# A change to a kernel

A Trainium2 kernel in raw Bass. Each change is traced through the code before it is run; then its result is given, and at the end why.

## The inputs

From the reference program:

~~~python
kernel_name = 'mk_perceiver_d2_seqx_r2_d7f2dc'
~~~

The reference program's inputs, by name, type and shape:

~~~text
x: float32 [1, 512, 512]
ctx_1024: float32 [1, 8192, 512]
mask_S2_ik0: int32 [8192]
L0_xattn_qkv_w: float32 [1536, 512]
L0_xattn_proj_w: float32 [512, 512]
L0_xattn_proj_b: float32 [512]
L0_attn_sin: float32 [2048, 32]
L0_attn_cos: float32 [2048, 32]
L0_attn_decay: float32 [16, 2, 1]
L0_attn_Wq: float32 [512, 512]
L0_attn_Wv: float32 [512, 512]
L0_attn_Wo: float32 [512, 512]
L0_attn_Wg: float32 [512, 512]
L0_attn_ln_g: float32 [512]
L0_attn_ln_b: float32 [512]
L0_ffn_w_gate: float32 [1536, 512]
L0_ffn_w_up: float32 [1536, 512]
L0_ffn_w_down: float32 [512, 1536]
L1_xattn_Wq: float32 [512, 512]
L1_xattn_Wkv: float32 [64, 512]
L1_xattn_Wc: float32 [512, 512]
L1_attn_W_in: float32 [2320, 512]
L1_attn_conv_w: float32 [1280, 4]
L1_attn_conv_b: float32 [1280]
L1_attn_dt_bias: float32 [16]
L1_attn_A_log: float32 [16]
L1_attn_D: float32 [16]
L1_attn_norm_w: float32 [1024]
L1_attn_W_out: float32 [512, 1024]
L1_ffn_w1: float32 [2048, 512]
L1_ffn_conv_w: float32 [2048, 1, 3]
L1_ffn_conv_b: float32 [2048]
L1_ffn_w2: float32 [512, 2048]
~~~

## The kernel

This version passes the check below. Parts that the changes do not touch are left out, as marked.

~~~python
from contextlib import ExitStack
import concourse.bass as bass
from concourse import mybir
F32 = mybir.dt.float32
F16 = mybir.dt.float16
BF16 = mybir.dt.bfloat16
I32 = mybir.dt.int32
U32 = mybir.dt.uint32
ALU = mybir.AluOpType
ACT = mybir.ActivationFunctionType
AX = mybir.AxisListType
RMAX = bass.bass_isa.ReduceOp.max
RADD = bass.bass_isa.ReduceOp.add
P = 128
D = 512
DT = D // P
N = 512
NT = N // P
M = 8192
MT = M // P
CH = 4
NCH = MT // CH
PAIRS = NCH // 2
EPS = 1e-5
ROUND = 12582912.0
FF0 = 1536
F0T = FF0 // P
QB = 32
ATT_H = 16
DH = D // ATT_H
SSM_H = 16
SSM_P = 64
SSM_I = SSM_H * SSM_P
SSM_N = 128
CONV = SSM_I + 2 * SSM_N
CVT = CONV // P
IT = SSM_I // P
PROJ = 2 * SSM_I + 2 * SSM_N + SSM_H
FF1 = 2048
F1T = FF1 // P
QP = PROJ // 4
W_UP = 64.0
NEG = -1e30
Q_SCALE = float(D // 8) ** -0.5
def layout(v, np):
    def arr(name):
        return np.asarray(v[name])
    def blocks32(w):
        o, i = w.shape
        return w.reshape(o // QB, QB, i // P, P // QB, QB).transpose(3, 1, 2, 0, 4).reshape(P, (i // P) * o)
    def columns(x):
        return x.reshape(-1, P).T
# ... lines 53 to 56 left out
    out = {
# ... lines 58 to 70 left out
        "Wk1T": np.tile(wkv[:DH].T, (1, P // DH)), "Wv1T": np.tile(wkv[DH:].T, (1, P // DH)),
# ... lines 72 to 82 left out
def perceiver_kernel(nc, a, out):
    ctx = ExitStack()
    with ctx:
        def sb(name, shape, dt):
            return ctx.enter_context(nc.sbuf_tensor(name, shape, dt))
        def sem(name):
            return ctx.enter_context(nc.semaphore(name))
        X = sb("X", [P, NT, D], F32)
        XN = sb("XN", [P, NT, D], F32)
        XT = sb("XT", [P, DT, N], F32)
        IDENT = sb("IDENT", [P, P], F32)
        ONES = sb("ONES", [P, P], F32)
        MEANW = sb("MEANW", [P, P], F32)
        UPPER = sb("UPPER", [P, P], F32)
        IDENTB = sb("IDENTB", [P, P], BF16)
        FUTUREB = sb("FUTUREB", [P, P], BF16)
        ZROW = sb("ZROW", [1, D], F16)
        MASKI = sb("MASKI", [P, MT], I32)
        MASK = sb("MASK", [P, MT], F32)
        W_RECIP = sb("W_RECIP", [P, 8], F32)
        W_MEAN = sb("W_MEAN", [P, 2], F32)
        MASKC = sb("MASKC", [P, 2, CH], F32)
        EPSC = sb("EPSC", [P, 1], F32)
        STATS = sb("STATS", [P, NT, 6], F32)
        MV = sb("MV", [P, NT, 2], F32)
        STD = sb("STD", [P, NT], F32)
        RSTD = sb("RSTD", [P, NT], F32)
        COLS = sb("COLS", [P, 64], F32)
        SM = sb("SM", [P, 64], F32)
        arena = sb("arena", [P, 178 * 256], F32)
        PS = ctx.enter_context(nc.psum_tensor("PS", [P, 8, 512], F32))
# ... lines 114 to 126 left out
        K = 1024
        def marks(*names):
            return {name: n + 1 for n, name in enumerate(names)}
        PE_MARK = marks("s0_close", "s0_den", "s1_mean", "s1_var", "s4_dt_psum", "s4_sums", "s5_row_psum", "s5_mag_psum", "s5_scale_psum")
        DVE_MARK = marks("s0_mask", "s1_rstd", "w_scale", "s3_memidx", "s4_dtb", "s4_dta", "s4_sums_read", "s4_la", "s5_xinv", "s5_row", "s5_scale",
                          "s5_out_scale")
        ACT_MARK = marks("s1_std", "s3_mks_hi", "s4_softplus", "s4_ela", "s4_rms")
        POOL_MARK = marks("s0_primed", "const_ready", "s1_wall", "s3_primed", "s3_iota", "s3_ones", "s4_pad", "s4_wout", "s5_pad")
# ... lines 135 to 137 left out
        pool_marks = sem("pool_marks")
# ... lines 139 to 156 left out
        def settle(eng):
            eng.sem_inc(settled, 1)
        def norm_tile(dve, stage, t):
            n = NT * stage + t + 1
            dve.bn_stats(STATS[:, t, :], X[:, t, :]).then_inc(ln_stats, 1)
            dve.wait_ge(ln_stats, n)
            dve.bn_aggr(MV[:, t, :], STATS[:, t, :]).then_inc(ln_var, 1)
            dve.wait_ge(ln_std, n)
            dve.reciprocal(RSTD[:, t:t + 1], STD[:, t:t + 1]).then_inc(ln_rstd, 1)
            dve.wait_ge(ln_rstd, n)
            return dve.tensor_scalar(XN[:, t, :], X[:, t, :], MV[:, t, 0:1], RSTD[:, t:t + 1],
                                     ALU.subtract, ALU.mult)
        def norm_act(act, stage):
            for t in range(NT):
                act.wait_ge(ln_var, NT * stage + t + 1)
                act.activation(STD[:, t:t + 1], MV[:, t, 1:2], ACT.Sqrt, bias=EPSC[:, 0:1]).then_inc(ln_std, 1)
        def add_tile(dve, stage, t, scale=None):
            dve.wait_ge(out_psum, NT * stage + t + 1)
            if scale is None:
                ins = dve.tensor_tensor(X[:, t, :], PS[:, 4 + t, :], X[:, t, :], ALU.add)
            else:
                ins = dve.scalar_tensor_tensor(out=X[:, t, :], in0=PS[:, 4 + t, :], scalar=scale, in1=X[:, t, :],
                                               op0=ALU.mult, op1=ALU.add)
            ins.then_inc(x_done, 1)
            dve.wait_ge(x_done, NT * stage + t + 1)
        def turn_tile(pe, stage, t):
            pe.wait_ge(ln_xn, NT * stage + t + 1)
            for c in range(DT):
                ins = pe.transpose(PS[:, c, t * P:(t + 1) * P], XN[:, t, c * P:(c + 1) * P], IDENT[:, :])
                if t == NT - 1:
                    ins.then_inc(xt_psum, 1)
        def keep_warm(pe, bank, rounds):
            with pe.Fori(0, rounds):
                for _ in range(8):
                    pe.matmul(PS[:, bank, 0:P], IDENT[:, :], ONES[:, :], start=True, stop=True)
        def matmul_split(pe, out, weights, moving, c, n):
            (w_hi, w_lo), (m_hi, m_lo) = weights, moving
            pe.matmul(out, w_hi, m_hi, start=(c == 0), stop=False)
            pe.matmul(out, w_hi, m_lo, start=False, stop=False)
            return pe.matmul(out, w_lo, m_hi, start=False, stop=(c == n - 1))
        def transpose_x_act(act, stage):
            for c in range(DT):
                act.wait_ge(xt_psum, DT * stage + c + 1)
                act.copy(XT[:, c, :], PS[:, c, :]).then_inc(xt_ready, 1)
        class Order:
            def __init__(self, eng, s):
                self.eng, self.s, self.n = eng, s, 0
            def __call__(self, ins):
                self.n += 1
                ins.then_inc(self.s, 1)
                self.eng.wait_ge(self.s, self.n)
            def note(self, ins):
                self.n += 1
                ins.then_inc(self.s, 1)
            def wait(self):
                self.eng.wait_ge(self.s, self.n)
        XT_HI = XT[:, 0:2, :].rearrange("p a b -> p (a b)").bitcast(F16).rearrange("p (c n) -> p c n", c=DT)
        XT_LO = XT[:, 2:4, :].rearrange("p a b -> p (a b)").bitcast(F16).rearrange("p (c n) -> p c n", c=DT)
        def split_x_act(act, stage):
            for c in range(DT):
                act.wait_ge(xt_psum, DT * stage + c + 1)
                act.copy(XT_HI[:, c, :], PS[:, c, :]).then_inc(xt_hi, 1)
        def split_x_dve(dve, before):
            for c in range(DT):
                dve.wait_ge(xt_hi, DT * before + c + 1)
                dve.tensor_tensor(XT_LO[:, c, :], PS[:, c, :], XT_HI[:, c, :], ALU.subtract).then_inc(xt_ready, 1)
        ST = view(0, [MT, N])
        CR = view(128 * K, [2, CH, 512])
        CHI = view(144 * K, [2, CH, 512], F16)
        CLO = view(152 * K, [2, CH, 512], F16)
        QHI = view(160 * K, [DT, N], F16)
        QLO = view(164 * K, [DT, N], F16)
        PHI = view(160 * K, [CH, N], F16)
        PLO = view(172 * K, [CH, N], F16)
        PSUMS = view(164 * K, [N])
        RUNMAX = view(168 * K, [N])
        COLMAX = view(170 * K, [N])
        WQ = view(0, [DT, D])
        WK = view(8 * K, [DT, D])
        WQK = view(16 * K, [DT, D])
        PROJT = XN
        WVT = XT
        O = view(0, [NT, D])
        Z = view(8 * K, [DT, D])
        BIAS = view(16 * K, [D])
# ... lines 242 to 268 left out
        BANKS = 8
        AHEAD_SPLIT = 2
        AHEAD_TILES = CH + 1
        AHEAD_BANK = BANKS
# ... lines 273 to 505 left out
        RW = view(18 * K, [4, DT, D])
        STATE = view(50 * K, [DT, N])
        SQ = STATE
        Y = view(58 * K, [DT, N])
        GATE = view(66 * K, [DT, N])
        RSTDB = view(74 * K, [N])
        WABS = view(0, [2, 2048])
        LAM, LNG, LNB = SM[:, 0:DT], SM[:, DT:2 * DT], SM[:, 2 * DT:3 * DT]
# ... lines 514 to 521 left out
        def s1_loads(sp):
            for n, name in enumerate(("WvT", "WqT", "WgT", "WoT")):
                sp.dma_start(RW[:, n], a[name].rearrange("(t p) c -> p t c", p=P)).then_inc(w_in[1], 16)
            for dst, name in ((LAM, "lam"), (LNG, "lng"), (LNB, "lnb")):
                sp.dma_start(dst, a[name]).then_inc(w_in[1], 16)
        def s1_pool(pool, link):
            scale_pieces(pool, 0, 9)
            pool.wait_ge(s1_abs, 8)
            pool.partition_all_reduce(COLS[:, 56:64], COLS[:, 48:56], P, RADD).then_inc(pool_marks, 1)
# ... lines 531 to 618 left out
        UP = view(0, [F0T, N])
        GT = view(24 * K, [F0T, N])
        SG = view(48 * K, [F0T, N])
        PIECE = FF0
        PIECES = 3 * F0T * D // PIECE
        FRAW = view(76 * K, [4, PIECE])
        NBLK = PIECE // QB
        BSC = view(100 * K, [PIECES, NBLK])
        BRC = view(102 * K + 512, [PIECES, NBLK])
        SPLIT = 8
        FW_HI = view(106 * K, [SPLIT, PIECE], F16)
        FW_LO = view(130 * K, [SPLIT, PIECE], F16)
        FWP = view(154 * K, [PIECES - SPLIT, PIECE])
        GU_HI = view(106 * K, [2, DT, FF0], F16)
        GU_LO = view(130 * K, [2, DT, FF0], F16)
        DNW = view(154 * K, [F0T, D])
        TILE_MAG = SM[:, 40:64].rearrange("p (a b) -> p a b", a=2)
        SLICES = 3
        PER = F0T // SLICES
        AM = COLS[:, 8:13]
        AR = COLS[:, 16:21]
        SC = COLS[:, 24:29]
        RC = COLS[:, 32:37]
# ... lines 642 to 663 left out
        def s2_loads(sp):
            for p in range(PIECES):
                if p >= 4:
                    sp.wait_ge(s2_w, p - 3)
                sp.dma_start(FRAW[:, p % 4, :], a["ffnB"][p]).then_inc(s2_raw[p % 4], 16)
# ... lines 669 to 688 left out
        def piece_low(pool, p):
            pool.wait_ge(s2_w_hi, p + 1)
            pool.tensor_tensor(FW_LO[:, p, :], FWP[:, p % 2, :], FW_HI[:, p, :], ALU.subtract).then_inc(s2_w_lo, 1)
        def scale_pieces(pool, start, end):
            for p in range(start, end):
                w = FRAW[:, p % 4, :].rearrange("p (k s) -> p k s", s=QB)
                pool.wait_ge(s2_brc, p + 1)
                pool.tensor_tensor(w, w, BRC[:, p, :].unsqueeze(2).to_broadcast([P, NBLK, QB]),
                                   ALU.mult).then_inc(s2_scaled, 1)
                if 3 <= p < SPLIT + 3:
                    piece_low(pool, p - 3)
        def add_round(act, p):
            act.wait_ge(s2_scaled, p + 1)
            act.activation(FRAW[:, p % 4, :], FRAW[:, p % 4, :], ACT.Copy, bias=ROUND).then_inc(s2_rounded, 1)
            if 2 <= p < SPLIT + 2:
                act.wait_ge(s2_w, p - 1)
                act.activation(FW_HI[:, p - 2, :], FWP[:, p % 2, :], ACT.Copy).then_inc(s2_w_hi, 1)
        def tiles(v, k):
            return v[:, k * PER:(k + 1) * PER, :]
        def s2_pool(pool, link):
            for n in range(4):
                if n == 1:
                    scale_pieces(pool, 9, PIECES)
                pool.wait_ge(s2_mag, n + 1)
                pool.partition_all_reduce(AR[:, n:n + 1], AM[:, n:n + 1], P, RMAX).then_inc(s2_all, 1)
            pool.wait_ge(s2_scale, 4)
            for k in range(SLICES):
                link(pool.tensor_scalar(tiles(UP, k), tiles(UP, k), RC[:, 3:4], ROUND, ALU.mult, ALU.add))
                pool.tensor_scalar(tiles(UP, k), tiles(UP, k), -ROUND, SC[:, 3:4], ALU.add, ALU.mult).then_inc(s2_up_q, 1)
            pool.wait_ge(s2_mag, 5)
            pool.partition_all_reduce(AR[:, 4:5], AM[:, 4:5], P, RMAX).then_inc(s2_all, 1)
        def take_up(act, start, end):
            for g in range(start, end):
                act.wait_ge(s2_up_psum, g + 1)
                act.activation(UP[:, g, :], PS[:, (F0T + g) % 8, :], ACT.Copy, scale=1.0 / W_UP).then_inc(s2_up, 1)
# ... lines 724 to 750 left out
        def s2_dve(dve, link):
            def scale_of(n, last=None):
                dve.wait_ge(s2_all, n + 1)
                if last is not None:
                    link(dve.tensor_scalar(AR[:, n:n + 1], AR[:, n:n + 1], SC[:, last:last + 1], None, ALU.mult))
                link(dve.tensor_scalar(SC[:, n:n + 1], AR[:, n:n + 1], 1.0 / 32767.0, 1e-12, ALU.mult, ALU.max))
                if last is None:
                    dve.reciprocal(RC[:, n:n + 1], SC[:, n:n + 1]).then_inc(s2_scale, 1)
                else:
                    link(dve.reciprocal(RC[:, n:n + 1], SC[:, n:n + 1]))
                    dve.tensor_scalar(RC[:, n:n + 1], RC[:, n:n + 1], SC[:, last:last + 1], None,
                                      ALU.mult).then_inc(s2_scale, 1)
                dve.wait_ge(s2_scale, n + 1)
            dve.wait_ge(s2_tmag, NT)
            dve.tensor_reduce(AM[:, 0:1], TILE_MAG[:, 0, 0:NT], AX.X, ALU.max).then_inc(s2_mag, 1)
            scale_of(0)
            link(dve.tensor_scalar(XN[:, :, :], XN[:, :, :], RC[:, 0:1], ROUND, ALU.mult, ALU.add))
            for t in range(NT):
                dve.tensor_scalar(XN[:, t, :], XN[:, t, :], ROUND, SC[:, 0:1], ALU.subtract, ALU.mult).then_inc(ln_xn, 1)
            split_x_dve(dve, 0)
            def tile_magnitude(n, v, g, copied):
                dve.wait_ge(copied, g + 1)
                dve.tensor_reduce(TILE_MAG[:, n, g:g + 1], v[:, g, :], AX.X, ALU.max,
                                  apply_absolute_value=True).then_inc(s2_tmag, 1)
# ... lines 775 to 778 left out
            dve.wait_ge(s2_tmag, NT + F0T)
            dve.tensor_reduce(AM[:, 1:2], TILE_MAG[:, 0, :], AX.X, ALU.max).then_inc(s2_mag, 1)
            scale_of(1)
            for k in range(SLICES):
# ... lines 783 to 797 left out
            dve.wait_ge(s2_tmag, NT + F0T + 8 + SLICES)
            dve.tensor_reduce(AM[:, 2:3], TILE_MAG[:, 0, 0:SLICES], AX.X, ALU.max).then_inc(s2_mag, 1)
            scale_of(2)
            for g in range(8, F0T):
                tile_magnitude(1, UP, g, s2_up)
            dve.wait_ge(s2_tmag, NT + 2 * F0T + SLICES)
            dve.tensor_reduce(AM[:, 3:4], TILE_MAG[:, 1, :], AX.X, ALU.max).then_inc(s2_mag, 1)
            scale_of(3)
            for k in range(SLICES):
# ... lines 807 to 812 left out
            dve.wait_ge(s2_tmag, NT + 2 * F0T + 2 * SLICES)
            dve.tensor_reduce(AM[:, 4:5], TILE_MAG[:, 1, 0:SLICES], AX.X, ALU.max).then_inc(s2_mag, 1)
            scale_of(4, last=2)
            for k in range(SLICES):
# ... lines 817 to 851 left out
        W12B = view(53 * K, [8, 2048], BF16)
        WQ1 = view(86 * K, [DT, D])
        WK1 = view(94 * K, [DT, P])
        WV1 = view(96 * K, [DT, P])
# ... lines 856 to 859 left out
        QHI3 = view(138 * K, [DT, N], F16)
        QLO3 = view(142 * K, [DT, N], F16)
        QST = view(37 * K, [ATT_H, N], F16)
        SHIFT = view(146 * K, [DT, 2, N], F16)
        TRAW = view(154 * K, [2048])
        TMID = view(162 * K, [2048])
        TOP8 = view(170 * K, [2, NT, 8])
        IDX8 = view(171 * K, [2, NT, 8], U32)
        TOPV = view(172 * K, [NCH, NT])
        TOPI = view(172 * K + 512, [NCH, NT])
        FROM_END = view(173 * K, [NCH, NT], I32)
        FROM_ENDF = view(173 * K + 512, [NCH, NT])
        BEST = view(174 * K, [NT])
        MEMIDX = view(174 * K + 64, [NT], U32)
        NMAX = view(174 * K + 512, [DT, NT, 4])
        MEM = view(154 * K, [NT, D])
        MEMT = view(162 * K, [DT, N])
        MKS = view(170 * K, [N], F16)
        MVAL = view(171 * K, [NT, DH])
        PT = view(106 * K, [16, N])
        ATTT = view(138 * K, [DT, N])
        DEN = view(154 * K, [N])
        WINH = view(0, [4 * DT, QP], F16)
        WINL = view(18 * K + 512, [4 * DT, QP], F16)
        WINRAW = [XN[:, 2 * b:2 * b + 2, :].rearrange("p a b -> p (a b)")[:, 0:QP] for b in range(2)]
        UNITS = NT * ATT_H
        GROUPS = DT
        PAIRS_G = 2 * NT
        ENTRIES = GROUPS * (PAIRS_G + 1)
        MSHIFT = 64.0
        LAG = 4
        s3_clip = sem("s3_clip")
        s3_whole = sem("s3_whole")
        s3_tern = sem("s3_tern")
# ... lines 894 to 897 left out
        s3_piece = sem("s3_piece")
        s3_q_psum = sem("s3_q_psum")
        s3_q_hi = sem("s3_q_hi")
        s3_q_lo = sem("s3_q_lo")
        s3_qst = sem("s3_qst")
# ... lines 903 to 905 left out
        s3_scores = sem("s3_scores")
        s3_max = sem("s3_max")
        s3_idx = sem("s3_idx")
# ... lines 909 to 911 left out
        s3_kv_psum = sem("s3_kv_psum")
        s3_kv = sem("s3_kv")
        s3_entry = sem("s3_entry")
        s3_taken = [sem("s3_taken_even"), sem("s3_taken_odd")]
        s3_row_hi = sem("s3_row_hi")
        s3_logits = sem("s3_logits")
        s3_p = sem("s3_p")
        s3_pv = sem("s3_pv")
        s3_den = sem("s3_den")
        s3_attt = sem("s3_attt")
        def s3_sp(sp):
            sp.wait_ge(s2_w, PIECES)
            sp.dma_start(WQ1, a["Wq1T"].rearrange("(t p) c -> p t c", p=P)).then_inc(w_in[3], 16)
            sp.dma_start(WK1, a["Wk1T"].rearrange("(t p) c -> p t c", p=P)).then_inc(w_in[3], 16)
            sp.dma_start(WV1, a["Wv1T"].rearrange("(t p) c -> p t c", p=P)).then_inc(w_in[3], 16)
            sp.dma_start(WC1, a["Wc1T"].rearrange("(t p) c -> p t c", p=P)).then_inc(w_in[3], 16)
            sp.wait_ge(pool_marks, POOL_MARK["s3_primed"])
            sp.wait_ge(s2_up_psum, F0T)
            with sp.Fori(0, PAIRS) as i:
# ... lines 931 to 935 left out
                for b in range(2):
                    sp.wait_ge(s3_win_lo, i * 2 + b + 1)
                    sp.dma_start(WINRAW[b], a["WinT"][i * 2 + b]).then_inc(s3_win[b], 16)
                sp.wait_ge(s3_clip, i + 1)
                sp.dma_start(TRAW, a["w12"][i]).then_inc(s3_piece, 16)
            for g in range(GROUPS):
                e = shift_entry(g)
                sp.wait_ge(s3_taken[e % 2], e // 2 + 1)
                for r in range(2):
                    sp.dma_start(QST[96 + r:97 + r, 4 * g:4 * g + 4, :], SHIFT[0:4, g, r, :]).then_inc(s3_qst, 16)
            sp.wait_ge(s3_logits, UNITS)
            s4_loads(sp)
        def shift_entry(g):
            return g * (PAIRS_G + 1) + PAIRS_G
        def s3_pool(pool, link):
# ... lines 951 to 958 left out
            with pool.Fori(0, PAIRS) as i:
                for b in range(2):
                    c = i * 2 + b
                    pool.wait_ge(s3_chunk[b], i * 16 + 16)
                    pool.wait_ge(s3_scores, c * CH + 1)
                    settle(pool)
                    pool.tensor_scalar(CHI3[:, b], CR3[:, b], 1.0, 0.0, ALU.mult, ALU.add).then_inc(s3_hi, 1)
                    pool.wait_ge(s3_hi, c + 1 + AHEAD_SPLIT)
                    pool.tensor_tensor(CLO3[:, b], CR3[:, b], CHI3[:, b], ALU.subtract).then_inc(s3_lo, 1)
                    pool.wait_ge(s3_win_hi, c + 1)
                    pool.tensor_tensor(WINL[:, c, :], WINRAW[b], WINH[:, c, :], ALU.subtract).then_inc(s3_win_lo, 1)
            pool.wait_ge(x_done, NT * 3)
            pool.iota(FROM_END, pattern=[[-CH * P, NCH], [0, NT]], base=M, channel_multiplier=0).then_inc(pool_marks, 1)
            pool.wait_ge(s3_tern, 8)
            pool.wait_ge(pool_marks, POOL_MARK["s3_iota"])
            pool.memset(MKS[96:98, :], MSHIFT).then_inc(pool_marks, 1)
            pool.wait_ge(dve_marks, DVE_MARK["s3_memidx"])
            for t in range(NT):
                pool.indirect_dma_start(out=MEM[:, t, :], out_offset=None, in_=a["ctx"],
                                        in_offset=bass.IndirectOffsetOnAxis(ap=MEMIDX[:, t:t + 1], axis=0)
                                        ).then_inc(s3_mem, 16)
        def s3_act(act, link):
            transpose_x_act(act, 3)
            for e in range(DT):
                act.wait_ge(s3_q_psum, e + 1)
                act.copy(QHI3[:, e, :], PS[:, 4 + e, :]).then_inc(s3_q_hi, 1)
            act.wait_ge(s3_q_hi, DT)
            act.wait_ge(s3_q_lo, DT)
            stacked = QST.rearrange("p (g j) n -> p j g n", j=4)
            for r, part in enumerate((QHI3, QLO3, QHI3)):
                for j in range(4):
                    act.dma_start(stacked[r * DH:(r + 1) * DH, j], part[j * DH:(j + 1) * DH, :, :]).then_inc(s3_qst, 16)
            with act.Fori(0, PAIRS) as i:
                for b in range(2):
                    c = i * 2 + b
                    act.wait_ge(s3_win[b], i * 16 + 16)
                    act.activation(WINRAW[b], WINRAW[b], ACT.Copy, scale=W_UP).then_inc(s3_win_up, 1)
                    act.wait_ge(s3_win_up, c + 1)
                    act.activation(WINH[:, c, :], WINRAW[b], ACT.Copy).then_inc(s3_win_hi, 1)
            for c in range(DT):
                act.wait_ge(s3_memt_psum, c + 1)
                act.copy(MEMT[:, c, :], PS[:, c, :]).then_inc(s3_memt, 1)
            act.wait_ge(s3_kv_psum, 1)
            act.activation(MKS[0:96, :], PS[0:96, 4, :], ACT.Copy, scale=float(DH) ** -0.5).then_inc(act_marks, 1)
            def shift_hi(g):
                e = shift_entry(g)
                act.wait_ge(s3_entry, e + 1)
                act.activation(SHIFT[0:4, g, 0, :], PS[0:4, 2 * (e % 2), :], ACT.Copy,
                               scale=1.0 / MSHIFT).then_inc(s3_row_hi, 1)
            shift_hi(0)
            for n in range(UNITS):
                act.wait_ge(s3_logits, n + 1)
                if n >= 16:
                    act.wait_ge(s3_pv, n // 4 - 3)
                act.activation(PT[:, n % 16, :], PS[:, 4 + n % 2, :], ACT.Exp).then_inc(s3_p, 1)
                if n % 16 == 10 and n // 16 < GROUPS - 1:
                    shift_hi(n // 16 + 1)
            norm_act(act, 4)
        def s3_dve(dve, link):
            for e in range(DT):
                dve.wait_ge(s3_q_hi, e + 1)
                dve.tensor_tensor(QLO3[:, e, :], PS[:, 4 + e, :], QHI3[:, e, :], ALU.subtract).then_inc(s3_q_lo, 1)
            with dve.Fori(0, PAIRS) as i:
                for b in range(2):
                    c = i * 2 + b
                    for t in range(NT):
                        dve.wait_ge(s3_scores, c * CH + t + 1 + AHEAD_TILES)
                        settle(dve)
                        dve.max(TOP8[:, b, t, :], PS[:, b * CH + t, :]).then_inc(s3_max, 1)
                    for t in range(NT):
                        dve.wait_ge(s3_max, c * CH + t + 1)
                        settle(dve)
                        dve.max_index(IDX8[:, b, t, :], TOP8[:, b, t, :], PS[:, b * CH + t, :]).then_inc(s3_idx, 1)
                    dve.tensor_copy(TOPV[:, c, :], TOP8[:, b, :, 0])
                    dve.wait_ge(s3_idx, c * CH + CH + AHEAD_BANK)
                    dve.tensor_copy(TOPI[:, c, :], IDX8[:, b, :, 0])
                dve.wait_ge(s3_piece, i * 16 + 16)
                dve.tensor_scalar(TMID, TRAW, W_RECIP[:, bass.ds(i, 1)], 1.0, ALU.mult, ALU.min).then_inc(s3_clip, 1)
                dve.wait_ge(s3_clip, i + 2)
                dve.tensor_scalar(TMID, TMID, -1.0, ROUND, ALU.max, ALU.add).then_inc(s3_whole, 1)
                dve.wait_ge(s3_whole, i + 1)
                dve.tensor_scalar(W12B[:, i, :], TMID, ROUND, None, ALU.subtract).then_inc(s3_tern, 1)
            dve.wait_ge(pool_marks, POOL_MARK["s3_iota"])
            link(dve.tensor_copy(FROM_ENDF, FROM_END))
            link(dve.tensor_reduce(BEST, TOPV.rearrange("p c t -> p t c"), AX.X, ALU.max))
            link(dve.tensor_tensor(TOPI, FROM_ENDF, TOPI, ALU.subtract))
            link(dve.tensor_tensor(TOPV, TOPV, BEST.unsqueeze(1).to_broadcast([P, NCH, NT]), ALU.is_equal))
            link(dve.tensor_tensor(TOPI, TOPI, TOPV, ALU.mult))
            link(dve.tensor_reduce(BEST, TOPI.rearrange("p c t -> p t c"), AX.X, ALU.max))
            dve.tensor_scalar(MEMIDX, BEST, -1.0, float(M), ALU.mult, ALU.add).then_inc(dve_marks, 1)
            dve.wait_ge(s3_kv_psum, 2)
            dve.wait_ge(act_marks, ACT_MARK["s3_mks_hi"])
            dve.scalar_tensor_tensor(out=MKS[64:96, :], in0=PS[64:96, 4, :], scalar=float(DH) ** -0.5,
                                     in1=MKS[64:96, :], op0=ALU.mult, op1=ALU.subtract).then_inc(s3_kv, 1)
            dve.tensor_copy(MVAL, PS[:, 5, 0:NT * DH].rearrange("p (a b) -> p a b", a=NT)).then_inc(s3_kv, 1)
            def take_max(e):
                g, i = e // (PAIRS_G + 1), e % (PAIRS_G + 1)
                dve.wait_ge(s3_entry, e + 1)
                bank = 2 * (e % 2)
                dve.tensor_reduce(NMAX[:, g, i // 2, 2 * (i % 2):2 * (i % 2) + 2], PS[:, bank:bank + 2, :], AX.X, ALU.max,
                                  negate=True).then_inc(s3_taken[e % 2], 1)
            def shift_lo(g):
                e = shift_entry(g)
                dve.wait_ge(s3_row_hi, g + 1)
                dve.scalar_tensor_tensor(out=SHIFT[0:4, g, 1, :], in0=PS[0:4, 2 * (e % 2), :], scalar=1.0 / MSHIFT,
                                         in1=SHIFT[0:4, g, 0, :], op0=ALU.mult, op1=ALU.subtract
                                         ).then_inc(s3_taken[e % 2], 1)
            def weighted(g):
                dve.wait_ge(s3_pv, 4 * g + 4)
                dve.reciprocal(DEN, PS[:, 7, :]).then_inc(s3_den, 1)
                dve.wait_ge(s3_den, g + 1)
                dve.tensor_tensor(ATTT[:, g, :], PS[:, 6, :], DEN, ALU.mult).then_inc(s3_attt, 1)
            for e in range(ENTRIES):
                g, i = e // (PAIRS_G + 1), e % (PAIRS_G + 1)
                if i < PAIRS_G:
                    take_max(e)
                    if g and i == 0:
                        shift_lo(g - 1)
                    if g >= 2 and i == 5:
                        weighted(g - 2)
            shift_lo(GROUPS - 1)
            for g in range(GROUPS - 2, GROUPS):
# ... lines 1081 to 1084 left out
        def s3_pe(pe):
            pe.wait_ge(w_in[3], 64)
            for e in range(DT):
# ... lines 1088 to 1092 left out
                ins.then_inc(s3_q_psum, 1)
            pe.wait_ge(s3_q_lo, DT)
            with pe.Fori(0, PAIRS) as i:
                for b in range(2):
# ... lines 1097 to 1099 left out
                    for t in range(NT):
                        pe.wait_ge(s3_idx, c * CH + t + 1)
                        bank = PS[:, b * CH + t, :]
                        cols = slice(t * P, (t + 1) * P)
                        for e in range(DT):
                            pe.matmul(bank, QHI3[:, e, cols], CHI3[:, b, e, :], start=(e == 0), stop=False)
                            pe.matmul(bank, QHI3[:, e, cols], CLO3[:, b, e, :], start=False, stop=False)
                            ins = pe.matmul(bank, QLO3[:, e, cols], CHI3[:, b, e, :], start=False,
                                            stop=(e == DT - 1))
                        ins.then_inc(s3_scores, 1)
            pe.wait_ge(s3_idx, MT + AHEAD_BANK)
            keep_warm(pe, 7, 6)
            pe.wait_ge(s3_mem, 16 * NT)
# ... lines 1113 to 1117 left out
            for c in range(DT):
                ins = pe.matmul(PS[:, 4, :], WK1[:, c, :], MEMT[:, c, :], start=(c == 0), stop=(c == DT - 1))
            ins.then_inc(s3_kv_psum, 1)
            for t in range(NT):
                for c in range(DT):
                    ins = pe.matmul(PS[:, 5, t * DH:(t + 1) * DH], MEMT[:, c, t * P:(t + 1) * P], WV1[:, c, 0:DH],
                                    start=(c == 0), stop=(c == DT - 1))
            ins.then_inc(s3_kv_psum, 1)
            pe.wait_ge(s3_kv, 2)
            pe.wait_ge(s3_qst, 12 * 16)
            pe.wait_ge(pool_marks, POOL_MARK["s3_ones"])
            def entry(e):
                g, i = e // (PAIRS_G + 1), e % (PAIRS_G + 1)
                bank = 2 * (e % 2)
                if e >= 2:
                    pe.wait_ge(s3_taken[e % 2], e // 2)
                if i < PAIRS_G:
                    t, pair = i // 2, i % 2
                    for k in range(2):
                        h = 4 * g + 2 * pair + k
                        ins = pe.matmul(PS[:, bank + k, :], QST[0:96, h, t * P:(t + 1) * P], MKS[0:96, :],
                                        start=True, stop=True)
                else:
                    pe.wait_ge(s3_taken[(e - 1) % 2], (e - 1) // 2 + 1)
                    for t in range(NT):
                        ins = pe.matmul(PS[0:4, bank, t * P:(t + 1) * P], NMAX[:, g, t, :], IDENT[:, :],
                                        start=True, stop=True)
                ins.then_inc(s3_entry, 1)
            def shifted(n):
                g, m, j = n // 16, (n // 4) % 4, n % 4
                if n % 16 == 0:
                    pe.wait_ge(s3_qst, 12 * 16 + 32 * (g + 1))
                if n >= 2:
                    pe.wait_ge(s3_p, n - 1)
                pe.matmul(PS[:, 4 + n % 2, :], MKS[0:98, m * P:(m + 1) * P], QST[0:98, 4 * g + j, :],
                          start=True, stop=True).then_inc(s3_logits, 1)
            def weigh(b):
                g, m = b // 4, b % 4
                pe.wait_ge(s3_p, 4 * b + 4)
                if m == 0 and g:
                    pe.wait_ge(s3_attt, g)
                for bank in (6, 7):
                    for j in range(4):
                        left = MVAL[:, m, :] if bank == 6 else ONES[:, 0:DH]
                        ins = pe.matmul(PS[DH * j:DH * (j + 1), bank, :], left, PT[:, (4 * b + j) % 16, :],
                                        start=(m == 0), stop=(m == NT - 1))
                ins.then_inc(s3_pv, 1)
            first = PAIRS_G + 1 + 4
            steps = (0, 2, 4, 6, 9, 10, 12, 14, 15)
            for e in range(first):
                entry(e)
            for n in range(UNITS + LAG):
                if n < UNITS:
                    shifted(n)
                    if n % 16 in steps:
                        e = first + 9 * (n // 16) + steps.index(n % 16)
                        if e < ENTRIES:
                            entry(e)
                if n >= LAG and (n - LAG) % 4 == 3:
                    weigh((n - LAG) // 4)
            pe.wait_ge(s3_attt, DT)
            for t in range(NT):
                for c in range(DT):
# ... lines 1181 to 1186 left out
        WIN_HI = view(0, [DT, PROJ], F16)
        WIN_LO = view(18 * K + 512, [DT, PROJ], F16)
        WOUT = view(37 * K, [IT, D])
        XBC = view(85 * K, [CVT, N + 3])
        CV = view(106 * K, [CVT, N])
        ZG = view(127 * K, [NT, SSM_I])
        YS = view(143 * K, [NT, SSM_I])
        DTX = view(85 * K, [SSM_I + SSM_P])
        WDTX = view(90 * K, [SSM_I])
        DECAY = view(94 * K, [SSM_H, P])
        BNAT = view(163 * K, [P])
        HS = view(102 * K, [SSM_I])
        TMP = view(159 * K, [SSM_I])
        YT_HI = view(106 * K, [IT, N], F16)
        YT_LO = view(114 * K, [IT, N], F16)
        WOUT_HI = view(0, [IT, D], F16)
        WOUT_LO = view(8 * K, [IT, D], F16)
        SMALL = 164 * K
        CONVW = view(SMALL, [CVT, 4])
        CONVB = view(SMALL + 256, [CVT])
        DTB = view(SMALL + 512, [SSM_H])
        ALOG = view(SMALL + 768, [SSM_H])
        SSMD = view(SMALL + 1024, [SSM_H])
        NORMW = view(SMALL + 1280, [IT])
        DTV = view(SMALL + 1536, [NT, SSM_H])
        DTA = view(SMALL + 1792, [NT, SSM_H])
        DTVA = view(SMALL + 1536, [2 * NT, SSM_H])
        SUMS = view(SMALL + 3584, [2, NT, SSM_H])
        DTE = view(SMALL + 2048, [NT, SSM_H])
        LA = view(SMALL + 4096, [3, NT, SSM_H])
        ELA = view(SMALL + 5120, [3, NT, SSM_H])
        NLA = view(SMALL + 2304, [NT, SSM_H])
        MS = view(SMALL + 3072, [NT])
        RMS = view(SMALL + 3328, [NT])
# ... lines 1221 to 1244 left out
        def heads(v, n=SSM_H):
            return v.rearrange("p (h c) -> p h c", h=n)
        def s4_loads(sp):
            sp.dma_start(WOUT, a["WoutT"].rearrange("(t p) c -> p t c", p=P)).then_inc(w_in[4], 16)
        def s4_sp(sp):
            sp.wait_ge(x_done, NT * 4)
            for dst, name in ((CONVW, "convw"), (CONVB, "convb"), (NORMW, "normw")):
                sp.dma_start(dst, a[name]).then_inc(small_in, 16)
            for dst, name in ((DTB, "dtb"), (ALOG, "alog"), (SSMD, "ssmd")):
                sp.dma_start(dst, a[name].partition_broadcast(P)).then_inc(small_in, 16)
        def s4_pool(pool, link):
            pool.wait_ge(x_done, NT * 4)
            pool.memset(XBC[:, :, 0:3], 0.0).then_inc(pool_marks, 1)
            pool.wait_ge(act_marks, ACT_MARK["s4_ela"])
            for q in range(NT):
# ... lines 1260 to 1324 left out
        def s4_dve(dve, link):
# ... lines 1326 to 1328 left out
            dve.scalar_tensor_tensor(out=DTV, in0=PS[:, 6, :].rearrange("p (t c) -> p t c", t=NT)[:, :, P - SSM_H:],
                                     scalar=1.0 / W_UP, in1=DTB.unsqueeze(1).to_broadcast([P, NT, SSM_H]),
                                     op0=ALU.mult, op1=ALU.add).then_inc(dve_marks, 1)
            dve.wait_ge(act_marks, ACT_MARK["s4_softplus"])
            link(dve.scalar_tensor_tensor(out=DTV, in0=DTV, scalar=0.0, in1=DTE, op0=ALU.max, op1=ALU.add))
            link(dve.tensor_scalar(ALOG, ALOG, -1.0, None, ALU.mult))
            dve.tensor_tensor(DTA, DTV, ALOG.unsqueeze(1).to_broadcast([P, NT, SSM_H]), ALU.mult).then_inc(dve_marks, 1)
            dve.wait_ge(pool_marks, POOL_MARK["s4_pad"])
            for g in range(CVT):
                dve.wait_ge(s4_conv_in, g + 1)
# ... lines 1339 to 1497 left out
        XQT = view(85 * K, [DT, N], BF16)
        HT = view(89 * K, [F1T, N + 2])
        CO = view(122 * K, [F1T, N])
        HQ = view(154 * K, [F1T, N], BF16)
        ROWSC = view(170 * K, [N])
        AMX = view(172 * K, [N])
        FCW = view(0, [F1T, 3])
        FCB = view(1 * K, [F1T])
        HABS = view(2 * K, [4, N])
        TAP1 = view(10 * K, [2, N])
        XCL = COLS[:, 0:4]
        XSC = COLS[:, 4:8]
        XINV = COLS[:, 8:12]
        HCL = COLS[:, 12:16]
        HSC = COLS[:, 16:20]
        OSC = COLS[:, 20:24]
# ... lines 1514 to 1523 left out
        def s5_sp(sp):
            sp.wait_ge(x_done, NT * 5)
            sp.dma_start(FCW, a["fconvw"]).then_inc(small_in, 16)
            sp.dma_start(FCB, a["fconvb"]).then_inc(small_in, 16)
# ... lines 1528 to 1563 left out
        def quantise_row_tile(dve, link, t):
            link(norm_tile(dve, 5, t))
            link(dve.tensor_reduce(XCL[:, t:t + 1], XN[:, t, :], AX.X, ALU.max, apply_absolute_value=True))
            link(dve.tensor_scalar(XCL[:, t:t + 1], XCL[:, t:t + 1], 1e-5, None, ALU.max))
            link(dve.reciprocal(XSC[:, t:t + 1], XCL[:, t:t + 1]))
            link(dve.tensor_scalar(XSC[:, t:t + 1], XSC[:, t:t + 1], 127.0, None, ALU.mult))
            link(dve.tensor_scalar(XN[:, t, :], XN[:, t, :], XSC[:, t:t + 1], ROUND, ALU.mult, ALU.add))
            dve.tensor_scalar(XN[:, t, :], XN[:, t, :], ROUND, None, ALU.subtract).then_inc(ln_xn, 1)
# ... lines 1572 to 1642 left out
        def _(sp):
            for part in (s0_sp, s3_sp, s4_sp, s5_sp):
                part(sp)
            sp.wait_ge(x_done, NT * 6)
            sp.dma_start(out.rearrange("(t p) c -> p t c", p=P), X[:, :, :]).then_inc(out_done, 16)
            sp.wait_ge(out_done, 16)
        @block.gpsimd
        def _(pool):
            link = Order(pool, pool_order)
            setup_pool(pool, link)
            for part in (s0_pool, s1_pool, s2_pool, s3_pool, s4_pool, s5_pool):
                part(pool, link)
        @block.scalar
        def _(act):
            link = Order(act, act_order)
            act.wait_ge(pool_marks, POOL_MARK["const_ready"])
            for part in (s0_act, s1_act, s2_act, s3_act, s4_act, s5_act):
                part(act, link)
        @block.vector
        def _(dve):
            link = Order(dve, dve_order)
            dve.wait_ge(x_in, 16)
            dve.wait_ge(pool_marks, POOL_MARK["const_ready"])
            for part in (s0_dve, s1_dve, s2_dve, s3_dve, s4_dve, s5_dve):
                part(dve, link)
        @block.tensor
        def _(pe):
            pe.wait_ge(pool_marks, POOL_MARK["const_ready"])
            for part in (s0_pe, s1_pe, s2_pe, s3_pe, s4_pe, s5_pe):
                part(pe)
def kernel(**inputs):
# ... lines 1674 to 1679 left out
    for name, value in layout(inputs, np).items():
        value = np.ascontiguousarray(value)
        arrays[f"in_{name}"] = value
        aps[name] = nc.dram_tensor(f"in_{name}", value.shape, mb.dt.from_np(value.dtype), kind="ExternalInput").ap()
    out = nc.dram_tensor("out_latents", (N, D), F32, kind="ExternalOutput").ap()
# ... lines 1685 to 1688 left out
~~~

## The check

Each version is built for the chip and then run in the instruction-level simulator with its race detector on. The run must end, and the outputs must be finite and agree with the reference within bounds. A version can fail by a data race, a semaphore race, a deadlock, NaN or inf, wrong values, a read of memory that it has not written, or a refusal by the build. The simulator fills memory that was never written with NaN and refuses most reads of bytes that still belong to an earlier tile.

## Change 1, to the kernel above

~~~diff
--- before.py
+++ after.py
@@ -940,8 +940,11 @@
                 sp.dma_start(TRAW, a["w12"][i]).then_inc(s3_piece, 16)
             for g in range(GROUPS):
                 e = shift_entry(g)
-                sp.wait_ge(s3_taken[e % 2], e // 2 + 1)
                 for r in range(2):
+                    if r == 0:
+                        sp.wait_ge(s3_row_hi, g + 1)
+                    else:
+                        sp.wait_ge(s3_taken[e % 2], e // 2 + 1)
                     sp.dma_start(QST[96 + r:97 + r, 4 * g:4 * g + 4, :], SHIFT[0:4, g, r, :]).then_inc(s3_qst, 16)
             sp.wait_ge(s3_logits, UNITS)
             s4_loads(sp)
@@ -982,12 +985,6 @@
             for e in range(DT):
                 act.wait_ge(s3_q_psum, e + 1)
                 act.copy(QHI3[:, e, :], PS[:, 4 + e, :]).then_inc(s3_q_hi, 1)
-            act.wait_ge(s3_q_hi, DT)
-            act.wait_ge(s3_q_lo, DT)
-            stacked = QST.rearrange("p (g j) n -> p j g n", j=4)
-            for r, part in enumerate((QHI3, QLO3, QHI3)):
-                for j in range(4):
-                    act.dma_start(stacked[r * DH:(r + 1) * DH, j], part[j * DH:(j + 1) * DH, :, :]).then_inc(s3_qst, 16)
             with act.Fori(0, PAIRS) as i:
                 for b in range(2):
                     c = i * 2 + b
@@ -995,6 +992,12 @@
                     act.activation(WINRAW[b], WINRAW[b], ACT.Copy, scale=W_UP).then_inc(s3_win_up, 1)
                     act.wait_ge(s3_win_up, c + 1)
                     act.activation(WINH[:, c, :], WINRAW[b], ACT.Copy).then_inc(s3_win_hi, 1)
+            act.wait_ge(s3_q_hi, DT)
+            act.wait_ge(s3_q_lo, DT)
+            stacked = QST.rearrange("p (g j) n -> p j g n", j=4)
+            for r, part in enumerate((QHI3, QLO3, QHI3)):
+                for j in range(4):
+                    act.dma_start(stacked[r * DH:(r + 1) * DH, j], part[j * DH:(j + 1) * DH, :, :]).then_inc(s3_qst, 16)
             for c in range(DT):
                 act.wait_ge(s3_memt_psum, c + 1)
                 act.copy(MEMT[:, c, :], PS[:, c, :]).then_inc(s3_memt, 1)
@@ -1021,23 +1024,27 @@
             with dve.Fori(0, PAIRS) as i:
                 for b in range(2):
                     c = i * 2 + b
-                    for t in range(NT):
-                        dve.wait_ge(s3_scores, c * CH + t + 1 + AHEAD_TILES)
-                        settle(dve)
-                        dve.max(TOP8[:, b, t, :], PS[:, b * CH + t, :]).then_inc(s3_max, 1)
-                    for t in range(NT):
-                        dve.wait_ge(s3_max, c * CH + t + 1)
-                        settle(dve)
-                        dve.max_index(IDX8[:, b, t, :], TOP8[:, b, t, :], PS[:, b * CH + t, :]).then_inc(s3_idx, 1)
+                    for t in range(NT + 1):
+                        if t < NT:
+                            dve.wait_ge(s3_scores, c * CH + t + 1 + AHEAD_TILES)
+                            settle(dve)
+                            dve.max(TOP8[:, b, t, :], PS[:, b * CH + t, :]).then_inc(s3_max, 1)
+                        if t:
+                            dve.wait_ge(s3_max, c * CH + t)
+                            settle(dve)
+                            dve.max_index(IDX8[:, b, t - 1, :], TOP8[:, b, t - 1, :],
+                                          PS[:, b * CH + t - 1, :]).then_inc(s3_idx, 1)
                     dve.tensor_copy(TOPV[:, c, :], TOP8[:, b, :, 0])
                     dve.wait_ge(s3_idx, c * CH + CH + AHEAD_BANK)
                     dve.tensor_copy(TOPI[:, c, :], IDX8[:, b, :, 0])
-                dve.wait_ge(s3_piece, i * 16 + 16)
-                dve.tensor_scalar(TMID, TRAW, W_RECIP[:, bass.ds(i, 1)], 1.0, ALU.mult, ALU.min).then_inc(s3_clip, 1)
-                dve.wait_ge(s3_clip, i + 2)
-                dve.tensor_scalar(TMID, TMID, -1.0, ROUND, ALU.max, ALU.add).then_inc(s3_whole, 1)
-                dve.wait_ge(s3_whole, i + 1)
-                dve.tensor_scalar(W12B[:, i, :], TMID, ROUND, None, ALU.subtract).then_inc(s3_tern, 1)
+                    if b == 0:
+                        dve.wait_ge(s3_piece, i * 16 + 16)
+                        dve.tensor_scalar(TMID, TRAW, W_RECIP[:, bass.ds(i, 1)], 1.0, ALU.mult,
+                                          ALU.min).then_inc(s3_clip, 1)
+                        dve.wait_ge(s3_clip, i + 2)
+                        dve.tensor_scalar(TMID, TMID, -1.0, ROUND, ALU.max, ALU.add).then_inc(s3_whole, 1)
+                        dve.wait_ge(s3_whole, i + 1)
+                        dve.tensor_scalar(W12B[:, i, :], TMID, ROUND, None, ALU.subtract).then_inc(s3_tern, 1)
             dve.wait_ge(pool_marks, POOL_MARK["s3_iota"])
             link(dve.tensor_copy(FROM_ENDF, FROM_END))
             link(dve.tensor_reduce(BEST, TOPV.rearrange("p c t -> p t c"), AX.X, ALU.max))
@@ -1046,11 +1053,9 @@
             link(dve.tensor_tensor(TOPI, TOPI, TOPV, ALU.mult))
             link(dve.tensor_reduce(BEST, TOPI.rearrange("p c t -> p t c"), AX.X, ALU.max))
             dve.tensor_scalar(MEMIDX, BEST, -1.0, float(M), ALU.mult, ALU.add).then_inc(dve_marks, 1)
-            dve.wait_ge(s3_kv_psum, 2)
             dve.wait_ge(act_marks, ACT_MARK["s3_mks_hi"])
             dve.scalar_tensor_tensor(out=MKS[64:96, :], in0=PS[64:96, 4, :], scalar=float(DH) ** -0.5,
                                      in1=MKS[64:96, :], op0=ALU.mult, op1=ALU.subtract).then_inc(s3_kv, 1)
-            dve.tensor_copy(MVAL, PS[:, 5, 0:NT * DH].rearrange("p (a b) -> p a b", a=NT)).then_inc(s3_kv, 1)
             def take_max(e):
                 g, i = e // (PAIRS_G + 1), e % (PAIRS_G + 1)
                 dve.wait_ge(s3_entry, e + 1)
@@ -1065,15 +1070,27 @@
                                          ).then_inc(s3_taken[e % 2], 1)
             def weighted(g):
                 dve.wait_ge(s3_pv, 4 * g + 4)
-                dve.reciprocal(DEN, PS[:, 7, :]).then_inc(s3_den, 1)
-                dve.wait_ge(s3_den, g + 1)
-                dve.tensor_tensor(ATTT[:, g, :], PS[:, 6, :], DEN, ALU.mult).then_inc(s3_attt, 1)
+                if g < GROUPS - 1:
+                    dve.tensor_copy(DEN, PS[:, 7, :]).then_inc(s3_den, 1)
+                    dve.tensor_copy(ATTT[:, g, :], PS[:, 6, :]).then_inc(s3_den, 1)
+                    dve.wait_ge(s3_den, 3 * g + 2)
+                    dve.reciprocal(DEN, DEN).then_inc(s3_den, 1)
+                    dve.wait_ge(s3_den, 3 * g + 3)
+                    dve.tensor_tensor(ATTT[:, g, :], ATTT[:, g, :], DEN, ALU.mult).then_inc(s3_attt, 1)
+                    dve.wait_ge(s3_attt, g + 1)
+                else:
+                    dve.reciprocal(DEN, PS[:, 7, :]).then_inc(s3_den, 1)
+                    dve.wait_ge(s3_den, 3 * g + 1)
+                    dve.tensor_tensor(ATTT[:, g, :], PS[:, 6, :], DEN, ALU.mult).then_inc(s3_attt, 1)
             for e in range(ENTRIES):
                 g, i = e // (PAIRS_G + 1), e % (PAIRS_G + 1)
                 if i < PAIRS_G:
-                    take_max(e)
                     if g and i == 0:
                         shift_lo(g - 1)
+                    take_max(e)
+                    if e == 2:
+                        dve.wait_ge(s3_kv_psum, 2)
+                        dve.tensor_copy(MVAL, PS[:, 7, 0:NT * DH].rearrange("p (a b) -> p a b", a=NT)).then_inc(s3_kv, 1)
                     if g >= 2 and i == 5:
                         weighted(g - 2)
             shift_lo(GROUPS - 1)
@@ -1118,12 +1135,7 @@
             for c in range(DT):
                 ins = pe.matmul(PS[:, 4, :], WK1[:, c, :], MEMT[:, c, :], start=(c == 0), stop=(c == DT - 1))
             ins.then_inc(s3_kv_psum, 1)
-            for t in range(NT):
-                for c in range(DT):
-                    ins = pe.matmul(PS[:, 5, t * DH:(t + 1) * DH], MEMT[:, c, t * P:(t + 1) * P], WV1[:, c, 0:DH],
-                                    start=(c == 0), stop=(c == DT - 1))
-            ins.then_inc(s3_kv_psum, 1)
-            pe.wait_ge(s3_kv, 2)
+            pe.wait_ge(s3_kv, 1)
             pe.wait_ge(s3_qst, 12 * 16)
             pe.wait_ge(pool_marks, POOL_MARK["s3_ones"])
             def entry(e):
@@ -1151,21 +1163,32 @@
                     pe.wait_ge(s3_p, n - 1)
                 pe.matmul(PS[:, 4 + n % 2, :], MKS[0:98, m * P:(m + 1) * P], QST[0:98, 4 * g + j, :],
                           start=True, stop=True).then_inc(s3_logits, 1)
-            def weigh(b):
+            def values():
+                for t in range(NT):
+                    for c in range(DT):
+                        ins = pe.matmul(PS[:, 7, t * DH:(t + 1) * DH], MEMT[:, c, t * P:(t + 1) * P], WV1[:, c, 0:DH],
+                                        start=(c == 0), stop=(c == DT - 1))
+                ins.then_inc(s3_kv_psum, 1)
+            def weigh(b, bank):
                 g, m = b // 4, b % 4
-                pe.wait_ge(s3_p, 4 * b + 4)
+                if bank == 6:
+                    pe.wait_ge(s3_p, 4 * b + 4)
+                    if b == 0:
+                        pe.wait_ge(s3_kv, 2)
                 if m == 0 and g:
-                    pe.wait_ge(s3_attt, g)
-                for bank in (6, 7):
-                    for j in range(4):
-                        left = MVAL[:, m, :] if bank == 6 else ONES[:, 0:DH]
-                        ins = pe.matmul(PS[DH * j:DH * (j + 1), bank, :], left, PT[:, (4 * b + j) % 16, :],
-                                        start=(m == 0), stop=(m == NT - 1))
-                ins.then_inc(s3_pv, 1)
+                    pe.wait_ge(s3_den, 3 * (g - 1) + (2 if bank == 6 else 1))
+                for j in range(4):
+                    left = MVAL[:, m, :] if bank == 6 else ONES[:, 0:DH]
+                    ins = pe.matmul(PS[DH * j:DH * (j + 1), bank, :], left, PT[:, (4 * b + j) % 16, :],
+                                    start=(m == 0), stop=(m == NT - 1))
+                if bank == 7:
+                    ins.then_inc(s3_pv, 1)
             first = PAIRS_G + 1 + 4
             steps = (0, 2, 4, 6, 9, 10, 12, 14, 15)
             for e in range(first):
                 entry(e)
+                if e == 1:
+                    values()
             for n in range(UNITS + LAG):
                 if n < UNITS:
                     shifted(n)
@@ -1173,8 +1196,11 @@
                         e = first + 9 * (n // 16) + steps.index(n % 16)
                         if e < ENTRIES:
                             entry(e)
-                if n >= LAG and (n - LAG) % 4 == 3:
-                    weigh((n - LAG) // 4)
+                if n >= LAG and n % 4 == 3:
+                    weigh((n - LAG) // 4, 6)
+                if n > LAG and n % 4 == 1:
+                    weigh((n - LAG - 2) // 4, 7)
+            weigh(UNITS // 4 - 1, 7)
             pe.wait_ge(s3_attt, DT)
             for t in range(NT):
                 for c in range(DT):
~~~

### Trace

1. Hunks in order.
- `s3_sp`: the QST row 96 DMA now waits on `s3_row_hi`; row 97 keeps `s3_taken`.
- `s3_act`: the 12 stacking DMAs (QHI3, QLO3 into QST, `s3_qst`) move behind the `Fori`, with their two waits.
- `s3_dve` loop: `max` and `max_index` interleave, and the ternary block (TRAW, TMID, W12B) moves into `b == 0`.
- The MVAL copy and `wait_ge(s3_kv_psum, 2)` move to `e == 2`, and the source becomes bank 7.
- `weighted`: groups 0 to 2 copy banks 7 and 6 out, `s3_den` three per group. `shift_lo` goes before `take_max`.
- `s3_pe`: `values()` writes bank 7 after entry 1. `weigh` is split by bank, only bank 7 increments `s3_pv`, and the call conditions in the loop change.

2. Can row 96 leave early? SHIFT[.., g, 0, :] is written by the activation that increments `s3_row_hi`; g=0 waits 1, g=3 waits 4. Row 97 waits `s3_taken[e % 2] >= e // 2 + 1`: e=8 gives 5, from e=0,2,4,6,8. That includes `shift_lo(0)`. Closed by the two waits.

3. Can the mixed `s3_qst` total be met by the wrong DMAs? `shifted(0)` waits 192+32. Group 1's row 96 needs entry 17, issued at n=9, behind that wait on PE. Group 2 needs entry 26: 13+9+4, n=25, behind `shifted(16)`'s wait of 256. Entry 8 itself comes after PE's wait of 192. No mixing.

4. Moved stacking DMAs. QHI3 is at 138K to 142K, QLO3 at 142K to 146K, QST at 37K to 53K. The first QST reader is entry 0, behind `pe.wait_ge(s3_qst, 12 * 16)`; the first printed later write of 138K is ATTT, after `s3_pv`. The loop's printed ACT work uses WINRAW and WINH, whose 16 chunks end at 18.5K. Both source waits travel with the block. No ring is visible, since MEMT copies need no QST.

5. `max_index` for tile t-1 waits `c * CH + t`. The old value for tile k was c*CH+k+1, and k=t-1 gives the same number. c=0 waits 1,2,3,4; c=15 ends at 64. The indices agree.

6. Ternary block at b=0: waits are piece 16i+16, clip i+2, whole i+1, with the same count per trip. SP issues the TRAW load of trip i after its WINRAW loads. Some SP chunk waits and the priming are left out; the printed waits of trip i for its WINRAW loads refer to `s3_win_lo` 2i+1 and 2i+2. Whether those are primed by two is not shown, so no cycle can be claimed.

7. MVAL. `values()` follows entry 1 and makes `s3_kv_psum` 2. DVE does `take_max(0)`, `(1)`, `(2)`, then waits 2. Entry 2 needs `s3_taken[0] >= 1`, available. `weigh(0, 6)` waits `s3_kv` 2. The MKS write keeps the ACT mark, which follows kv_psum 1. This closes.

8. `shift_lo` before `take_max`: e=8 is even and e=9 odd, so the parity counts are unchanged. Entry 10 waits even 5, supplied by `shift_lo(0)`. At g=1 the row needs Exp 10, whose logits are issued before entry 19 waits odd 9. No ring.

9. New calls to `weigh`, with LAG=4, UNITS=64, n from 0 to 67.
Bank 6, `if n >= LAG and n % 4 == 3`: n=7 gives b=0, n=11 b=1, n=19 b=3, n=67 b=15. Right.
Bank 7, `if n > LAG and n % 4 == 1`: n=5 is the first, since 5 > 4 and 5 % 4 = 1. The argument is (5-4-2)//4 = -1//4 = -1 in Python. Then n=9 gives 0, n=13 1, n=17 2, n=21 3, n=65 14; the tail call gives 15. That is 17 calls for 16 blocks.

10. What does `weigh(-1, 7)` do? g=-1, m=3. It has no `m == 0` wait. It multiplies ONES by PT[:, (-4+j)%16], slots 12 to 15, at 130K to 138K, before Exp 12 to 15 has written them. FW_LO and GU_LO occupied those bytes in stage 2, so this is not shown to be never-written memory. The output is aimed at bank 7 with `start=False`, and `weigh(0, 7)` later starts there with `start=True`. The MVAL read was ordered by entry 5's wait for `take_max(3)`. So the values themselves may vanish. But if that matmul completes, `ins.then_inc(s3_pv, 1)` runs: `s3_pv` is one ahead from here on.

11. Who consumes `s3_pv`? First ACT: Exp 16 waits 1, now met by the bogus call. Its slot 0 was read at n=7 and n=9, and Exp 16 also waits `s3_logits` 17, issued at n=16 behind those matmuls. Matmuls complete in program order, per the Trainium skill's TensorE page, so this reuse is still covered.

12. Next DVE: `weighted(0)` waits `s3_pv >= 4`. Increments now are n=5 (1), n=9 (2), n=13 (3), n=17 (4). The fourth belongs to `weigh(2, 7)`, not `weigh(3, 7)`. DVE gets there at e=23 after `take_max(23)`; entry 23 is 13+9+1, issued at n=18. Does anything else order block 3? `weigh(3, 6)` is at n=19 and `weigh(3, 7)` at n=21. Neither precedes entry 23 or the fourth increment, and `s3_kv` and `s3_taken` say nothing of them. So `dve.tensor_copy(DEN, PS[:, 7, :])` and `dve.tensor_copy(ATTT[:, g, :], PS[:, 6, :])` read banks 7 and 6 while PE's m=3 matmuls write those banks with no ordering. The Trainium skill's PSUM page makes such a same-bank pair a collision as well.

13. Do PE's new waits help? `weigh(4, 6)` waits `s3_den` 2 and `weigh(4, 7)` waits 1; these protect group 1's start only, not group 0's last block. The later groups repeat the fault: `s3_pv` 8, 12 and 16 all arrive one block early. At g=3, 16 is reached by b=14 at n=65, before the n=67 and tail calls. The `s3_den` arithmetic itself, 3g+2, 3g+3 and 3g+1 for g=3, is consistent.

14. Weighing. The denominator and numerator of a group can be read without the last quarter of the keys, which would also give wrong finite values. The unordered PSUM access exists whatever the timing, and the detector is on, so it is met before any output comparison. Stale slots 12 to 15 are a lesser risk, as is an unseen priming count. The forecast is a data race on PSUM banks 6 and 7 between `weighted(0)` and block 3's `weigh`.

Verdict before the run: it fails with a data race (chance of passing: 4 in 100).

### Result

The version failed with a data race.

~~~text
RaceCondition: Single-core race (core 0)
WRITE(arena) without proper synchronization with prior op WRITE(arena) which is DVE instruction #710, but this WRITE is only synchronized with DVE instructions through #709.
Prior Instruction I-2837 : DVE Max out=[dt.float32@arena_set+43552:[[45568, 128], [1, 8]]] in=[dt.float32@PS_set+2048:[[4096, 128], [1, 512]]]  update:S[s3_max]++1
Current Instruction I-565 :  PL Memset wait:S[pool_marks]>=5 out=[dt.float16@arena_set+8836096:[[91136, 2], [1, 512]]] mode=Const constant=21504  update:S[pool_marks]++1
~~~

## Trying a fix

The prior write, DVE `Max` #710, starts at fp32 offset 43552, or 170K + 128 bytes: `TOP8[:, 1, 0, :]`. The current write is Pool's memset of `MKS[96:98, :]`, also based at 170K. It waits for `s3_tern` 8. The change moved the ternary block under `b == 0`, so the eighth increment comes before chunk 15's `max` calls instead of after them. Step 6 compared counts and missed this use of the last one. The memset must follow the `max` and `max_index` calls and also the `TOPV` copy that reads `TOP8`; `s3_idx` 72 would leave that copy out. The wait for mark `s3_memidx`, already next on Pool, covers all of them. Separately, step 12's fault stands: `weigh(-1, 7)` at n=5 would put `s3_pv` one ahead, so the call must start at n=9.

~~~diff
--- before.py
+++ after.py
@@ -975,6 +975,6 @@
             pool.wait_ge(s3_tern, 8)
             pool.wait_ge(pool_marks, POOL_MARK["s3_iota"])
+            pool.wait_ge(dve_marks, DVE_MARK["s3_memidx"])
             pool.memset(MKS[96:98, :], MSHIFT).then_inc(pool_marks, 1)
-            pool.wait_ge(dve_marks, DVE_MARK["s3_memidx"])
             for t in range(NT):
                 pool.indirect_dma_start(out=MEM[:, t, :], out_offset=None, in_=a["ctx"],
@@ -1199,5 +1199,5 @@
                 if n >= LAG and n % 4 == 3:
                     weigh((n - LAG) // 4, 6)
-                if n > LAG and n % 4 == 1:
+                if n > LAG + 1 and n % 4 == 1:
                     weigh((n - LAG - 2) // 4, 7)
             weigh(UNITS // 4 - 1, 7)
~~~

`s3_memidx` follows every use of `TOP8` on DVE and needs only `s3_iota`, which Pool has already signalled, so the swap adds no ring and keeps the order of `pool_marks`. Bank 7 calls become n=9 to 65 plus the tail: 16 calls, with `s3_pv` 4 at n=21, before PE waits for `s3_den` at n=23. What remains is the risk in left-out lines, such as the end of `s3_dve`; a pass is likely. Chance of passing: 86 in 100.

The patched version passed the check.

The run confirms the two edits together; neither was tested alone, and the patched version was not run on a chip. Both cure: TOP8's uses now precede the memset, and `weigh(-1, 7)` is gone. Given up is the memset's overlap with the linked reductions. It could also stand after the gathers, since MEM ends at 162K. "needs only `s3_iota`" is false: the mark also follows the DVE loop, with its `s3_scores` and `s3_piece` waits.

## Why change 1 failed

The rule is in the code's views: one engine may overwrite bytes that another engine has used only behind a wait, or a chain of waits, that covers every earlier access to them. The old ternary block stood after both halves of a trip, and that place alone ordered the last uses of `TOP8` before the memset of `MKS[96:98, :]`. A count that gates a read must likewise be out of reach until the block being read is complete. A chip is exposed too, since the Trainium skill says engines meet only through semaphores: a Max could overwrite the shift rows.

The trace in hindsight. The outcome, a data race, was forecast rightly, but at another place than the one that the run reported. Step 6 had the moved block but checked only its own counts, and never asked who waits on `s3_tern`.

Step 14 is false where it says of its forecast race on banks 6 and 7 that "it is met before any output comparison": the run stopped at a pair in the arena. Step 4 is false: the chunks "end at 18.5K". 16 × 580 × 2 is 18,560 bytes, or 18.125K.

Steps 9, 12 and 13 recount correctly, with 17 bank-7 calls and `s3_pv` one early. That second fault was read from the code and never reported by a run. Step 6's doubt about priming rested on left-out lines; the pass closes it in the simulator.

To carry over. When a block that increments a semaphore moves earlier inside a loop, list every engine that waits on that semaphore and check which work, now after the increment, the wait used to cover, especially where views share arena bytes.
